# A change to a kernel

A Trainium2 kernel in raw Bass. Each change is traced through the code before it is run; then its result is given, and at the end why.

## The inputs

The reference program's inputs, by name, type and shape:

~~~text
dense_ctx: float32 [1024, 16]
ids: int32 [1024, 32]
tbl_0: float32 [1000, 16]
tbl_1: float32 [1250, 16]
tbl_2: float32 [1000, 16]
tbl_3: float32 [125000, 16]
tbl_4: float32 [1250, 16]
tbl_5: float32 [125000, 16]
tbl_6: float32 [1000, 16]
tbl_7: float32 [1250, 16]
tbl_8: float32 [1250, 16]
tbl_9: float32 [125000, 16]
tbl_10: float32 [12500, 16]
tbl_11: float32 [12500, 16]
tbl_12: float32 [125000, 16]
tbl_13: float32 [1250, 16]
tbl_14: float32 [125000, 16]
tbl_15: float32 [125000, 16]
tbl_16: float32 [12500, 16]
tbl_17: float32 [1250, 16]
tbl_18: float32 [1000, 16]
tbl_19: float32 [12500, 16]
tbl_20: float32 [12500, 16]
tbl_21: float32 [1250, 16]
tbl_22: float32 [1000, 16]
tbl_23: float32 [1250, 16]
tbl_24: float32 [1000, 16]
tbl_25: float32 [1250, 16]
tbl_26: float32 [1000, 16]
tbl_27: float32 [1250, 16]
tbl_28: float32 [12500, 16]
tbl_29: float32 [1250, 16]
tbl_30: float32 [1000, 16]
tbl_31: float32 [1250, 16]
W_top1: float32 [208, 512]
b_top1: float32 [512]
W_top2: float32 [512, 256]
b_top2: float32 [256]
W_top3: float32 [256, 1]
L0_rec_W0: float32 [32, 32, 64]
L0_rec_W1: float32 [32, 64, 64]
L0_rec_W2: float32 [32, 64, 64]
~~~

## The kernel

This version passes the check below. Parts that the changes do not touch are left out, as marked.

~~~python
from contextlib import ExitStack
import numpy as np
import concourse.bass as bass
from concourse import mybir
F32 = mybir.dt.float32
I32 = mybir.dt.int32
BF16 = mybir.dt.bfloat16
ALU = mybir.AluOpType
ACT = mybir.ActivationFunctionType
AX_X = mybir.AxisListType.X
B, M, D = 1024, 32, 16
H = 64
P = 128
NT = B // P
SIDES, BLOCKS, ROWS = 2, 2, 32
COLS = ROWS * D
WIDE = BLOCKS * COLS
TILES = M * H // P
TILES0 = 16 * M // P
F1, F2 = 512, 256
NCTX = 16
PARTS = 3
K3 = H + NCTX
A, Bs = 0, 1
QUADS, Q = 4, 32
SLOTS = M // QUADS
TURNS = 2
V, W, X = range(3)
ROTATIONS = np.array([[1, 2, 3, 4], [6, 9, 11, 14], [12, 13, 15, 16]])
GROUPS = 16
PER_GROUP = P // GROUPS
X_ROWS = M + M // 2
PITCH = B * D + 1088
E_SHIFT = (2, 3)
# ... lines 35 to 37 left out
WRAP = SLOTS
PHASES = [(0, 0, A), (0, 1, A), (0, 0, Bs), (0, 2, A), (0, 1, Bs)]
for _i in range(NT):
    PHASES += [(_i, 2, A)] if _i > 0 else []
    PHASES += [(_i + 1, 0, A)] if _i + 1 < NT else []
    PHASES += [(_i, 2, Bs)]
    if _i + 1 < NT:
        PHASES += [(_i + 1, 0, Bs), (_i + 1, 1, A), (_i + 1, 1, Bs)]
NUMBER = {ph: n for n, ph in enumerate(PHASES)}
def pool_share(i, layer, side):
    if layer == 0:
        return 0
    if i == 0:
        return 4 if (layer, side) == (1, A) else 3
    if i == NT - 1 or (i == NT - 2 and layer == 2):
        return 5
    return {(1, A): 4, (1, Bs): 4, (2, A): 3, (2, Bs): 2}[layer, side]
POOL_AT = {0: (), 2: (5, 10), 3: (4, 8, 11), 4: (3, 6, 9, 11), 5: (2, 4, 6, 8, 10)}
LATE_AT = (5, 7, 9, 11)
def tile_of(turn, slot):
    return turn * SLOTS + slot % 2 * (SLOTS // 2) + slot // 2
def steps_of(i, layer, side):
    if layer == 0:
        return [("dve", tile, bank, sb) for tile, bank, sb in (LAYER0_FIRST if (i, side) == (0, A) else LAYER0)]
    share = pool_share(i, layer, side)
    dve = [("dve", tile_of(turn, s), turn, s) for turn in range(TURNS)
           for s in range(SLOTS - share if turn == 0 else SLOTS)]
    pool = [("pool", tile_of(0, s), 0, s) for s in range(SLOTS - share, SLOTS)]
    out = []
    for k, step in enumerate(dve):
        at = POOL_AT[share] if (i, layer) != (0, 1) or side else LATE_AT
        while pool and at[share - len(pool)] == k:
            out.append(pool.pop(0))
        out.append(step)
    return out
STEPS = [steps_of(*ph) for ph in PHASES]
STEP_ENDS = np.cumsum([len(s) for s in STEPS]).tolist()
DVE_STEPS = [(n, k) for n, s in enumerate(STEPS) for k, step in enumerate(s) if step[0] == "dve"]
POOL_STEPS = [(n, k) for n, s in enumerate(STEPS) for k, step in enumerate(s) if step[0] == "pool"]
DVE_COUNT = {nk: c + 1 for c, nk in enumerate(DVE_STEPS)}
POOL_COUNT = {nk: c + 1 for c, nk in enumerate(POOL_STEPS)}
def step_count(n, k):
    return STEP_ENDS[n] - len(STEPS[n]) + k + 1
def last_use(n, bank):
    return max(DVE_COUNT[n, k] for k, step in enumerate(STEPS[n]) if step[0] == "dve" and step[2] == bank)
def slot_users(i, side, slot, who, count):
    return max([count[n, k] for layer in (1, 2) for n in [NUMBER[i, layer, side]]
                for k, step in enumerate(STEPS[n]) if step[0] == who and step[3] == slot], default=0)
RING, POOL_RING, ACCS, OUTS = 6, 4, 3, 2
IN_PHASE = {(0, 1, A): 0, (0, 2, A): 7, (0, 1, Bs): 7, (0, 2, Bs): 8, (1, 1, A): 5, (1, 1, Bs): 5}
EARLY = 20
def later_gathers():
    queue = [(j, m) for j in range(2, NT) for m in range(M)]
    out = {}
    at = 0
    for i, layer, side in PHASES:
        count = {0: 0, 1: (M - EARLY) // 2, 2: EARLY // 2}[layer]
        count = IN_PHASE.get((i, layer, side), 0 if i == 0 else count)
        out[i, layer, side] = queue[at:at + count]
        at += count
    return out
LATER = later_gathers()
SUM_ROWS = [(layer, side) for layer in range(3) for side in range(SIDES)]
LAST_IN3 = Bs * BLOCKS * ROWS
SUMS = {}
for _n, _ph in enumerate(PHASES[:-1]):
    SUMS.setdefault(next(m for m in range(_n + 1, len(PHASES)) if PHASES[m][1]), []).append(_ph)
def sums_after(n, k):
    at = {1: (8,), 2: (7, 9)}[len(SUMS[n])] if n in SUMS else ()
    return [SUMS[n][at.index(k)]] if k in at else []
SUMMED = [ph for n in sorted(SUMS) for ph in SUMS[n]] + [PHASES[-1]]
H1_AT, H2_AT, Y_AT = (1, Bs, 12), (2, A, 6), (2, A, 13)
PICKED = (((0, 2), (6, 24)), ((18, 22, 26, 30),), ((4, 8), (1,)), ((7, 17, 27),), ((13, 21, 29),), ((23, 25), (31,)))
PICKS = [(0, g) for g in range(6)] + [(1, g) for g in range(4)]
LINES, PER_LINE = 125, (8, 10)
MOST = max(PER_LINE)
WHOLE = 1.5 * 2 ** 23
SPREAD_AT = (0, 1, 2, 3, 0, 1, 4, 4, 4, 4)
ACC_AT = (0, 1, 2, 0, 1, 2, 1, 2, 1, 2)
HOTS = 3
PICKED_EVEN = 3
def earlier_user(banks, q):
    return max([k + 1 for k in range(q) if banks[k] == banks[q]], default=0)
ALL_PICKED = sorted(m for group in PICKED for run in group for m in run)
GATHERED = [[m for m in range(M) if m not in [t for j, g in PICKS if j == i for run in PICKED[g] for t in run]]
            for i in range(NT)]
FIRST_GATHERS = [[m for m in GATHERED[0] if m % 2 == odd] for odd in range(2)]
W0_LOADS = 12
LOADED_BY_ACT = (0, 2, 18, 22, 4, 8, 7, 13, 23, 25)
N_TOP_LOADS = 6
TURNED = ((0, 0, A),)
def build(nc, ids, ctx_t, tables, sel, ident, w0a, w0b, w0d, w1, w2, wt1, bt1, wt2, bt2, wt3, out):
    with ExitStack() as stack:
        def sb(name, shape, dt=F32):
            return stack.enter_context(nc.sbuf_tensor(name, shape, dt))
        def sem(name):
            return stack.enter_context(nc.semaphore(name))
        w0_sb = sb("w0_sb", [P, TILES0, H])
        w0d_sb = sb("w0d_sb", [P, H])
        w1_sb = sb("w1_sb", [P, TILES, H])
        w2_sb = sb("w2_sb", [P, TILES, H])
        wt1_sb = sb("wt1_sb", [P, 2, F1])
        wt2_sb = sb("wt2_sb", [P, F1 // P, F2])
        wt3_sb = sb("wt3_sb", [P, F2 // P])
        bt1_sb = sb("bt1_sb", [P, F1 // P])
        bt2_sb = sb("bt2_sb", [P, F2 // P])
        idx = sb("idx", [P, NT, M], I32)
        emb = sb("emb", [P, 2, M, D])
        x0rep = sb("x0rep", [P, X0_GROUPS, SLOTS, WIDE])
        lay = sb("lay", [P, SIDES, len(E_SHIFT), WIDE])
        squares = sb("squares", [P, SIDES, WIDE])
        xk_copy = sb("xk_copy", [P, SIDES, WIDE])
        z = sb("z", [P, RING, WIDE])
        z_pool = sb("z_pool", [P, POOL_RING, WIDE])
        quotient = sb("quotient", [P, len(PER_LINE), M])
        line = sb("line", [P, 2, len(PER_LINE), M], BF16)
        rest = sb("rest", [P, 2, len(PER_LINE), M])
        count_p = sb("count_p", [P, 1])
        count_j = sb("count_j", [P, MOST])
        ident_f = sb("ident_f", [P, P])
        ident_b = sb("ident_b", [P, P], BF16)
        mask = sb("mask", [P, 2, 4 * MOST])
        select = sb("select", [M // 2, P])
        from_row = sb("from_row", [M // 2, P])
        layer_out = sb("layer_out", [P, OUTS, COLS])
        row_sums = sb("row_sums", [P, 2, len(SUM_ROWS), ROWS])
        in12 = sb("in12", [P, P])
# ... lines 165 to 171 left out
        lines = flat[0:LINES, 0:lines_end].rearrange("p (t c) -> p t c", c=MOST * D)
        hots_end = lines_end + HOTS * COLS
        hots = flat[0:LINES, lines_end:hots_end].rearrange("p (k c) -> p k c", c=COLS)
        chosen = flat[:, hots_end:hots_end + 2 * COLS].rearrange("p (k c) -> p k c", c=COLS)
        def per_line(m):
            return tables[m].shape[0] // LINES
        def of_group(g):
            group = [m for run in PICKED[g] for m in run]
            n = per_line(group[0])
            return group, len(group), n, PER_LINE.index(n)
        w0a_sb, w0b_sb = [z[:, n, 0:TILES0 * H].rearrange("p (t k) -> p t k", t=TILES0) for n in range(2)]
        xk = stack.enter_context(nc.psum_tensor("xk", [P, TURNS, WIDE], F32))
        acc = stack.enter_context(nc.psum_tensor("acc", [P, ACCS, COLS], F32))
        top = stack.enter_context(nc.psum_tensor("top", [P, COLS], F32))
        def spread_bank(q):
            k = SPREAD_AT[q]
            return xk[:, k // 2, k % 2 * COLS:(k % 2 + 1) * COLS] if k < 4 else top
        w0ab_in = sem("w0ab_in")
        w0_summed = sem("w0_summed")
# ... lines 191 to 193 left out
        w0_in = sem("w0_in")
        w1_in = sem("w1_in")
        w2_in = sem("w2_in")
        top_in = sem("top_in")
# ... lines 198 to 225 left out
        xk_ready = [sem(f"xk_ready{turn}") for turn in range(TURNS)]
        half_filled = sem("half_filled")
        z_ready = sem("z_ready")
        z_pool_ready = sem("z_pool_ready")
        step_done = sem("step_done")
        acc_taken = sem("acc_taken")
        reduced = sem("reduced")
        cleared = sem("cleared")
# ... lines 234 to 250 left out
        x0_rows = nc.dram_tensor("x0_rows", (X_ROWS, PITCH), F32)
        w0_twice = nc.dram_tensor("w0_twice", (P // M, 2, M * TILES0 * H), F32).ap()
        w1_wrap = nc.dram_tensor("w1_wrap", (P, WRAP, H), F32)
        w2_wrap = nc.dram_tensor("w2_wrap", (P, WRAP, H), F32)
        block = stack.enter_context(nc.Block())
        def lays_before(i, side):
            return sum((j, 0, side) not in TURNED for j in range(i + 1))
        def copied_before(n):
            return sum(PHASES[m][1] < 2 for m in range(n + 1))
        def load_w0(queue, lo, hi):
            here_by = [0 * ROTATIONS[V], 0 * ROTATIONS[W], ROTATIONS[V], 0 * ROTATIONS[X]]
            there_by = [ROTATIONS[V], ROTATIONS[W], ROTATIONS[W], ROTATIONS[X]]
            for t, q in [divmod(n, P // M) for n in range(lo, hi)]:
                shift = int(there_by[t][q] - here_by[t][q])
                r = (shift - 1) // 2
                first = 0 if shift % 2 == 0 else 1
                start = int(first - here_by[t][q]) % M
                rows = w0_twice[q].rearrange("n (r t k) -> (n r) t k", r=M, t=TILES0)[start:start + M, t, :]
                tiles = w0_sb[r::PER_GROUP, 0:TILES0:TILES0 - 1, :] if shift % 2 == 0 else w0_sb[r::PER_GROUP, 1:3, :]
                queue.dma_start(tiles, rows.rearrange("(g e) k -> g e k", e=2)).then_inc(w0_in, 16)
        def make_wrap(queue, wrap, src, done):
            for at, t in ((0, TILES - WRAP // 2), (WRAP // 2, 0)):
                queue.dma_start(bass.AP(wrap, at * H, [[WRAP * H, P], [1, WRAP // 2 * H]]),
                                src[:, t:t + WRAP // 2, :].rearrange("p t k -> p (t k)")).then_inc(done, 16)
        def save_first(queue, odd):
            queue.wait_ge(gathered_first[odd], 16 * len(FIRST_GATHERS[odd]))
            queue.wait_ge(picked_out, PICKED_EVEN if odd == 0 else len(PICKED))
            for lo, hi, row in ((0, M, odd), (0, X_ROWS - M, M + odd)):
                dst = bass.AP(x0_rows, row * PITCH, [[D, P], [2 * PITCH, (hi - lo) // 2], [1, D]])
                queue.dma_start(dst, emb[:, 0, lo + odd:hi:2, :]).then_inc(saved_first[odd], 16)
        def load_lines(queue, by_act, g):
            for m in of_group(g)[0]:
                if (m in LOADED_BY_ACT) == by_act:
                    queue.dma_start(lines[:, ALL_PICKED.index(m), 0:per_line(m) * D],
                                    tables[m].rearrange("(p j) d -> p (j d)", p=LINES)).then_inc(lines_in[g], 16)
        @block.sync
        def _(sp):
# ... lines 288 to 296 left out
            for g in range(2, len(PICKED)):
                load_lines(sp, False, g)
            make_wrap(sp, w1_wrap, w1, w1_wrap_in)
            sp.dma_start(idx[:, 2:NT, :], ids[2 * P:B, :].rearrange("(t p) m -> p t m", p=P)).then_inc(idx_in, 16)
            def save_x0(i, lo, hi, row, done):
                dst = bass.AP(x0_rows, row * PITCH + i * P * D, [[D, P], [PITCH, hi - lo], [1, D]])
                sp.dma_start(dst, emb[:, i % 2, lo:hi, :]).then_inc(done, 16)
            def columns(i, side):
                return (i * SIDES + side) * WIDE
            def load_lay(i, side, n):
                src = bass.AP(x0_rows, E_SHIFT[n] * PITCH + columns(i, side),
                              [[2 * PITCH, GROUPS], [2 * PITCH, PER_GROUP], [1, WIDE]])
                sp.dma_start(lay[:, side, n, :], src).then_inc(lay_in[side][n], 16)
            def load_rows(i, side):
                if i == 0:
                    sp.wait_ge(cleared, 1)
                sp.dma_start(squares[0:M, side, :],
                             bass.AP(x0_rows, columns(i, side), [[PITCH, M], [1, WIDE]])).then_inc(rows_in[side], 16)
            def load_x0(i, side, slot):
                g = (i * SIDES + side) % X0_GROUPS
                src = bass.AP(x0_rows, slot * PITCH + columns(i, side),
                              [[2 * PITCH, GROUPS], [0, PER_GROUP], [1, WIDE]])
                sp.dma_start(x0rep[:, g, slot, :], src).then_inc(x0_in[g][slot], 16)
            def load_side(i, side):
                if i > 0:
                    sp.wait_ge(step_done, STEP_ENDS[NUMBER[i - 1, 0, side]])
                load_rows(i, side)
                load_lay(i, side, 0)
                if i > 0:
                    load_lay(i, side, 1)
                for slot in range(SLOTS):
                    bi, bs = divmod(i * SIDES + side - X0_GROUPS, SIDES)
                    if bi >= 0:
                        sp.wait_ge(z_ready, slot_users(bi, bs, slot, "dve", DVE_COUNT))
                        used = slot_users(bi, bs, slot, "pool", POOL_COUNT)
                        if used:
# ... lines 333 to 376 left out
        def _(pool):
            def gather(i, m, landed):
                pool.indirect_dma_start(
                    out=emb[:, i % 2, m, :], out_offset=None, in_=tables[m],
                    in_offset=bass.IndirectOffsetOnAxis(ap=idx[:, i, m:m + 1], axis=0),
                ).then_inc(landed, 16)
# ... lines 383 to 397 left out
            def gather_later(j, m):
                if m == 0:
                    if j == 2:
                        pool.wait_ge(idx_in, 16)
                        for odd in range(2):
                            pool.wait_ge(saved_first[odd], 32)
                    else:
                        pool.wait_ge(x0_saved[j % 2], 32 * ((j - 1) // 2))
                gather(j, m, gathered[j % 2])
            for n, (i, layer, side) in enumerate(PHASES):
# ... lines 408 to 412 left out
                for c, k in enumerate(mine):
# ... lines 414 to 419 left out
                    pool.wait_ge(x0_in[g % X0_GROUPS][slot], 16 * (g // X0_GROUPS + 1))
                    pool.wait_ge(xk_copied, copied_before(NUMBER[i, layer - 1, side]))
                    count = POOL_COUNT[n, k]
                    if count > POOL_RING:
                        pool.wait_ge(step_done, step_count(*POOL_STEPS[count - 1 - POOL_RING]))
                    pool.tensor_mul(z_pool[:, (count - 1) % POOL_RING, :], x0rep[:, g % X0_GROUPS, slot, :],
                                    xk_copy[:, side, :]).then_inc(z_pool_ready, 1)
        @block.tensor
        def _(pe):
            halves = [slice(n * H, (n + 1) * H) for n in range(2)]
            def keep_busy(count, at):
                for n in range(2 * count):
                    pe.matmul(at[halves[n % 2], :], w1_sb[:, 0, :],
                              w1_sb[:, 0:COLS // H, :].rearrange("p t k -> p (t k)"), start=True, stop=True)
            def columns_of(m, half):
                return slice(m * P + half * H, m * P + (half + 1) * H)
            def make_h1(i):
# ... lines 437 to 440 left out
                for m in range(F1 // P):
# ... lines 442 to 444 left out
                    for half in range(2):
                        last = pe.matmul(top[halves[half], m * P:(m + 1) * P], wt1_sb[0:K3, 1, columns_of(m, half)],
                                         in3[:], start=False, stop=True)
                last.then_inc(unit_ready, 1)
            def make_h2(i):
                pe.wait_ge(unit_taken, 3 * i + 1)
                for m in range(F2 // P):
                    for k in range(F1 // P):
                        for half in range(2):
                            last = pe.matmul(top[halves[half], m * P:(m + 1) * P], wt2_sb[:, k, columns_of(m, half)],
                                             h1[:, k, :], start=(k == 0), stop=(k == F1 // P - 1))
                last.then_inc(unit_ready, 1)
            def make_y(i):
                pe.wait_ge(unit_taken, 3 * i + 2)
                for k in range(F2 // P):
                    for half in range(2):
                        last = pe.matmul(top[halves[half], 0:1], h2[:, k, halves[half]], wt3_sb[:, k:k + 1],
                                         start=(k == 0), stop=(k == F2 // P - 1))
                last.then_inc(unit_ready, 1)
            def make_last():
                h1_bank = [xk[:, m // 2, m % 2 * COLS:m % 2 * COLS + P] for m in range(F1 // P)]
                h2_bank = [acc[:, (len(PHASES) + m) % ACCS, 0:P] for m in range(F2 // P)]
                pe.wait_ge(last_in12, 1)
                for m in range(F1 // P):
                    for half in range(2):
                        pe.matmul(h1_bank[m][halves[half], :], wt1_sb[:, 0, columns_of(m, half)], in12[:],
                                  start=True, stop=False)
                keep_busy(1, top)
# ... lines 473 to 475 left out
                for m in range(F1 // P):
                    for half in range(2):
                        op = pe.matmul(h1_bank[m][halves[half], :], wt1_sb[0:K3, 1, columns_of(m, half)], in3[:],
                                       start=False, stop=True)
                    op.then_inc(last_h1_made, 1)
                pe.wait_ge(acc_taken, len(PHASES) - 1)
                for k in range(F1 // P):
                    if k % 2 == 0:
                        pe.wait_ge(last_h1_act, k // 2 + 1)
                    else:
                        pe.wait_ge(last_h1_dve, k // 2 + 1)
                    for m in range(F2 // P):
                        for half in range(2):
                            op = pe.matmul(h2_bank[m][halves[half], :], wt2_sb[:, k, columns_of(m, half)], h1[:, k, :],
                                           start=(k == 0), stop=(k == F1 // P - 1))
                        if k == F1 // P - 1:
# ... lines 492 to 496 left out
            def spread_lines(q):
                i, g = PICKS[q]
                group, _, _, kind = of_group(g)
                pe.wait_ge(lines_known, i + 1)
                if earlier_user(SPREAD_AT, q):
                    pe.wait_ge(hot, earlier_user(SPREAD_AT, q))
                for t, m in enumerate(group):
                    op = pe.matmul(spread_bank(q)[0:LINES, t * P:(t + 1) * P],
                                   line[:, i, kind, m:m + 1].to_broadcast([P, LINES]), ident_b[:], start=True, stop=True)
                op.then_inc(spread, 1)
            def pick(q):
                _, g = PICKS[q]
                group, _, n, _ = of_group(g)
                pe.wait_ge(lines_in[g], 16 * len(group))
                pe.wait_ge(hot, q + 1)
                if earlier_user(ACC_AT, q):
                    pe.wait_ge(cleared_out, earlier_user(ACC_AT, q))
                for t, m in enumerate(group):
                    op = pe.matmul(acc[:, ACC_AT[q], t * n * D:(t + 1) * n * D], hots[:, q % HOTS, t * P:(t + 1) * P],
                                   lines[:, ALL_PICKED.index(m), 0:n * D], start=True, stop=True)
                op.then_inc(picked, 1)
            def turn_rows(odd):
                pe.wait_ge(gathered_first[odd], 16 * len(FIRST_GATHERS[odd]))
                pe.wait_ge(picked_out, PICKED_EVEN if odd == 0 else len(PICKED))
                if odd:
                    pe.wait_ge(rows_copied, 1)
                else:
                    pe.wait_ge(hot, 4)
                for d in range(D):
                    op = pe.matmul(xk[0:M // 2, 1, d * BLOCKS * ROWS:(d + 1) * BLOCKS * ROWS], emb[:, 0, odd:M:2, d], ident_f[:, 0:BLOCKS * ROWS],
                                   start=True, stop=True)
                op.then_inc(rows_turned, 1)
            def select_rows(layout):
                pe.wait_ge(rows_copied, layout + 1)
                if layout == 0:
                    pe.wait_ge(hot, 6)
                for c in range(BLOCKS):
                    for half in range(2):
                        op = pe.matmul(xk[halves[half], layout, c * COLS:(c + 1) * COLS], select[:, halves[half]],
                                       lay[0:M // 2, A, layout, c * COLS:(c + 1) * COLS], start=True, stop=True)
                op.then_inc(xk_ready[layout], 1)
            pe.wait_ge(constants, 4)
# ... lines 539 to 562 left out
            for n, (i, layer, side) in enumerate(PHASES):
                w = {0: w0_sb, 1: w1_sb, 2: w2_sb}[layer]
                bank = acc[:, n % ACCS, :]
                if (i, layer, side) == (0, 2, A):
                    pe.wait_ge(w2_in, 16 * 12)
                if n >= ACCS:
                    pe.wait_ge(acc_taken, n - ACCS + 1)
                else:
                    pe.wait_ge(cleared_out, max(q + 1 for q in range(len(PICKS)) if ACC_AT[q] == n))
                if n == 1:
                    pe.wait_ge(w1_in, 16 * 12)
                for k, (who, tile, _, _) in enumerate(STEPS[n]):
                    if i > 0 and (layer, side, k) == H1_AT:
                        make_h1(i - 1)
                    if i > 0 and (layer, side, k) == H2_AT:
                        make_h2(i - 1)
                    if i > 0 and (layer, side, k) == Y_AT:
                        make_y(i - 1)
                    if who == "pool":
                        src = z_pool[:, (POOL_COUNT[n, k] - 1) % POOL_RING, :]
                        pe.wait_ge(z_pool_ready, POOL_COUNT[n, k])
                    else:
                        src = z[:, (DVE_COUNT[n, k] - 1) % RING, :]
                        pe.wait_ge(z_ready, DVE_COUNT[n, k])
                    last = k == len(STEPS[n]) - 1
                    if layer == 0 and last:
                        pe.wait_ge(squares_ready, i * SIDES + side + 1)
                        for c in range(BLOCKS):
                            pe.matmul(bank[c * H:(c + 1) * H, :], w0d_sb[:],
                                      squares[:, side, c * COLS:(c + 1) * COLS],
                                      start=False, stop=False)
                    for c in range(BLOCKS):
                        mm = pe.matmul(bank[c * H:(c + 1) * H, :], w[:, tile, :], src[:, c * COLS:(c + 1) * COLS],
                                       start=(k == 0), stop=last)
                    mm.then_inc(step_done, 1)
            make_last()
        @block.scalar
        def _(act):
            def load_w(dst, src, tiles, done, pieces):
                half = SLOTS // 2
                for turn, lo, hi, h, t in pieces:
                    for odd in range(2):
                        at = turn * SLOTS + odd * half
                        rows = bass.AP(src, ((odd * H + h) * tiles + t) * H,
                                       [[(PER_GROUP * tiles + 1) * H, hi - lo], [tiles * H, PER_GROUP], [1, half * H]])
                        act.dma_start(dst[lo * PER_GROUP:hi * PER_GROUP, at:at + half, :].rearrange("p t k -> p (t k)"),
                                      rows).then_inc(done, 16)
            STRAIGHT = ((0, 0, 8, 0, 0), (0, 8, 12, 0, 8), (1, 0, 4, Q, 0), (1, 4, 12, 0, 4))
            WRAPPED = ((0, 12, 16, Q, 0), (1, 12, 16, 0, 0))
            def copy_rows(odd):
                act.wait_ge(rows_turned, odd + 1)
                act.activation(lay[0:M // 2, A, odd, :].rearrange("p (b d) -> p b d", d=D),
                               xk[0:M // 2, 1, :].rearrange("p (d b) -> p b d", d=D), ACT.Copy).then_inc(rows_copied, 1)
            for g in range(len(PICKED)):
                load_lines(act, True, g)
            act.wait_ge(cleared, 1)
            act.dma_start(w0d_sb[0:M, :], w0d).then_inc(w0d_in, 16)
            act.wait_ge(w0_twice_in, 32)
            load_w0(act, 0, 8)
            copy_rows(0)
            load_w0(act, 8, W0_LOADS)
            load_w(w1_sb, w1.tensor, TILES, w1_in, STRAIGHT[:2])
            save_first(act, 1)
            copy_rows(1)
            load_w(w1_sb, w1.tensor, TILES, w1_in, STRAIGHT[2:])
            def square(i, side):
                act.wait_ge(rows_in[side], 16 * (i + 1))
                of_side = squares[0:M, side, :]
                act.activation(of_side, of_side, ACT.Square).then_inc(squares_ready, 1)
            square(0, A)
            act.wait_ge(w1_wrap_in, 32)
            load_w(w1_sb, w1_wrap, WRAP, w1_in, WRAPPED)
            make_wrap(act, w2_wrap, w2, w2_wrap_in)
            def fill_first(n):
                if PHASES[n] in TURNED:
                    return
                i, layer, side = PHASES[n]
                if layer == 0 and n:
                    square(i, side)
                if n:
                    act.wait_ge(z_ready, last_use(n - 1, 0))
                if layer == 0:
                    act.wait_ge(lay_in[side][0], 16 * lays_before(i, side))
                    src = lay[:, side, 0, :]
                else:
                    act.wait_ge(xk_copied, copied_before(NUMBER[i, layer - 1, side]))
                    src = xk_copy[:, side, :]
                act.activation(xk[:, 0, :], src, ACT.Copy).then_inc(xk_ready[0], 1)
            def fill_first_at_once(n):
                i, layer, side = PHASES[n]
                bank = acc[:, (n - 1) % ACCS, :]
                act.wait_ge(step_done, STEP_ENDS[n - 1])
                for half in range(2):
                    op = act.activation(xk[half * H:(half + 1) * H, 0, 0:COLS], bank[0:H, :], ACT.Relu)
                op.then_inc(xk_ready[0], 1)
            def fill_second(n):
                if PHASES[n] in TURNED:
                    return
                i, layer, side = PHASES[n]
                if n:
                    act.wait_ge(z_ready, last_use(n - 1, 1))
                if layer == 0:
                    act.wait_ge(lay_in[side][1], 16 * lays_before(i, side))
                    act.activation(xk[:, 1, :], lay[:, side, 1, :], ACT.Copy).then_inc(xk_ready[1], 1)
                else:
                    act.wait_ge(xk_copied, copied_before(NUMBER[i, layer - 1, side]))
                    for q in range(QUADS):
                        other = q ^ 1
                        op = act.activation(xk[q * Q:(q + 1) * Q, 1, :],
                                            xk_copy[other * Q:(other + 1) * Q, side, :], ACT.Copy)
                    op.then_inc(xk_ready[1], 1)
            def evacuate(n):
                i, layer, side = PHASES[n]
                bank = acc[:, n % ACCS, :]
                act.wait_ge(step_done, STEP_ENDS[n])
                if n == 0:
                    act.wait_ge(half_filled, 1)
                if layer < 2:
                    for c in range(BLOCKS):
                        for half in range(2):
                            op = act.activation(xk_copy[half * H:(half + 1) * H, side, c * COLS:(c + 1) * COLS],
                                                bank[c * H:(c + 1) * H, :], ACT.Relu)
                    op.then_inc(xk_copied, 1)
                if n >= OUTS:
                    act.wait_ge(reduced, SUMMED.index(PHASES[n - OUTS]) + 1)
                act.activation(layer_out[:, n % OUTS, :], bank, ACT.Relu).then_inc(acc_taken, 1)
            def inputs(i, rows=range(len(SUM_ROWS))):
                if i > 0:
                    act.wait_ge(unit_ready, 3 * (i - 1) + 1)
                for row in rows:
                    layer, side = SUM_ROWS[row]
                    dst = in12[layer * H:(layer + 1) * H, :] if layer < 2 else in3[0:H, :]
                    act.wait_ge(reduced, SUMMED.index((i, layer, side)) + 1)
                    for c in range(BLOCKS):
                        at = (side * BLOCKS + c) * ROWS
                        op = act.activation(dst[:, at:at + ROWS], row_sums[c * H:(c + 1) * H, i % 2, row, :], ACT.Copy)
                if row == len(SUM_ROWS) - 1:
                    op.then_inc(inputs_in, 1)
                elif row == rows[-1]:
                    op.then_inc(last_in12, 1)
            def take_h1(i):
                if i == 0:
                    act.wait_ge(top_in, 16 * N_TOP_LOADS)
                act.wait_ge(unit_ready, 3 * i + 1)
                for m in range(F1 // P):
                    op = act.activation(h1[:, m, :], top[:, m * P:(m + 1) * P], ACT.Relu,
                                        bias=bt1_sb[:, m:m + 1])
                op.then_inc(unit_taken, 1)
            def take_h2(i):
                act.wait_ge(unit_ready, 3 * i + 2)
                for m in range(F2 // P):
                    op = act.activation(h2[:, m, :], top[:, m * P:(m + 1) * P], ACT.Relu,
                                        bias=bt2_sb[:, m:m + 1])
                op.then_inc(unit_taken, 1)
            def take_y(i):
                act.wait_ge(unit_ready, 3 * i + 3)
                if i > 0:
                    act.wait_ge(y_out, 16 * i)
                act.activation(y_sb[:], top[:, 0:1], ACT.Copy).then_inc(unit_taken, 1)
            taken = 0
            for n, (i, layer, side) in enumerate(PHASES):
                short = n > 0 and PHASES[n - 1][1] == 0
                before_top = PHASES[n - 1][0] - 1 if n > 0 and PHASES[n - 1][1:] == H2_AT[:2] else None
                if before_top == -1:
                    before_top = None
                before = n - 1 if not short else 0
                if layer:
                    before = max(before, NUMBER[i, layer - 1, side] + 1)
                if n == 1:
                    fill_first_at_once(n)
                while taken < before:
                    evacuate(taken)
                    taken += 1
                if n != 1:
                    fill_first(n)
                if i > 0 and (layer, side) == (2, A):
                    inputs(i - 1)
                if before_top is not None:
                    take_h2(before_top)
                fill_second(n)
                if n == 1:
                    act.wait_ge(x0_in[0][SLOTS - 1], 16)
                    load_w(w2_sb, w2.tensor, TILES, w2_in, STRAIGHT)
                    act.wait_ge(w2_wrap_in, 32)
                    load_w(w2_sb, w2_wrap, WRAP, w2_in, WRAPPED)
                    act.dma_start(in3[H:K3, :], ctx_t[:, 0:P]).then_inc(ctx_in, 16)
                if short:
                    while taken < n:
                        evacuate(taken)
                        taken += 1
                if (layer, side) == (2, A) and i > 0:
                    take_h1(i - 1)
                if before_top is not None:
                    take_y(before_top)
            while taken < len(PHASES) - 1:
                evacuate(taken)
                taken += 1
            inputs(NT - 1, range(len(SUM_ROWS) - 1))
            bank = acc[:, taken % ACCS, :]
            act.wait_ge(step_done, STEP_ENDS[taken])
            act.wait_ge(reduced, SUMMED.index(PHASES[taken - OUTS]) + 1)
            for n in range(2):
                cols = slice(n * COLS // 2, (n + 1) * COLS // 2)
                act.activation(layer_out[:, taken % OUTS, cols], bank[:, cols], ACT.Relu).then_inc(last_out, 1)
            act.wait_ge(last_summed, 2)
            act.activation(in3[0:H, LAST_IN3:LAST_IN3 + ROWS], row_sums[0:H, (NT - 1) % 2, len(SUM_ROWS) - 1, :], ACT.Copy
                           ).then_inc(last_in3_act, 1)
            for m in range(0, F1 // P, 2):
                act.wait_ge(last_h1_made, m + 1)
                act.activation(h1[:, m, :], xk[:, m // 2, 0:P], ACT.Relu, bias=bt1_sb[:, m:m + 1]
                               ).then_inc(last_h1_act, 1)
            act.wait_ge(last_h2_made, 1)
            act.activation(h2[:, 0, :], acc[:, len(PHASES) % ACCS, 0:P], ACT.Relu, bias=bt2_sb[:, 0:1]
                           ).then_inc(last_h2_act, 1)
            act.wait_ge(last_y_made, 1)
            act.activation(y_last[:], top[0:1, 0:P], ACT.Copy).then_inc(last_y_taken, 1)
        @block.vector
        def _(dve):
# ... lines 781 to 801 left out
            def find_lines(q):
                _, count, _, _ = of_group(PICKS[q][1])
                dve.wait_ge(spread, q + 1)
                if q >= HOTS:
                    dve.wait_ge(picked, q - HOTS + 1)
                dve.tensor_scalar(hots[:, q % HOTS, 0:count * P], spread_bank(q)[0:LINES, 0:count * P],
                                  count_p[0:LINES, 0:1], None, ALU.is_equal).then_inc(hot, 1)
            def run_of(tile, m):
                return tile[:, m[0]:m[-1] + 1:m[1] - m[0] if len(m) > 1 else 1]
            def find_rows(q):
                i, g = PICKS[q]
                _, _, n, kind = of_group(g)
                dve.wait_ge(rests_known, i + 1)
                at = 0
                for run in PICKED[g]:
                    shape = [P, len(run), n]
                    op = dve.tensor_tensor(mask[:, q % 2, at * n:(at + len(run)) * n].rearrange("p (t j) -> p t j", j=n),
                                           run_of(rest[:, i, kind], run).unsqueeze(2).to_broadcast(shape),
                                           count_j[:, 0:n].unsqueeze(1).to_broadcast(shape), ALU.is_equal)
                    at += len(run)
                op.then_inc(masked, 1)
            def clear_others(q):
                _, count, n, _ = of_group(PICKS[q][1])
                dve.wait_ge(picked, q + 1)
                dve.wait_ge(masked, q + 1)
                wide = count * n * D
                dve.tensor_tensor(chosen[:, q % 2, 0:wide].rearrange("p (r d) -> p r d", d=D),
                                  acc[:, ACC_AT[q], 0:wide].rearrange("p (r d) -> p r d", d=D),
                                  mask[:, q % 2, 0:count * n].unsqueeze(2).to_broadcast([P, count * n, D]), ALU.mult
                                  ).then_inc(cleared_out, 1)
            def take_rows(q):
                i, g = PICKS[q]
                _, count, n, _ = of_group(g)
                dve.wait_ge(cleared_out, q + 1)
                rows = chosen[:, q % 2, 0:count * n * D].rearrange("p (t j d) -> p t d j", j=n, d=D)
                at = 0
                for run in PICKED[g]:
                    op = dve.tensor_reduce(run_of(emb[:, i], run), rows[:, at:at + len(run)], AX_X, ALU.add)
                    at += len(run)
                op.then_inc(picked_out, 1)
            def pick_rows(q):
                clear_others(q)
                if q + 1 < len(PICKS):
                    find_rows(q + 1)
                if q + 2 < len(PICKS):
                    find_lines(q + 2)
                take_rows(q)
            dve.wait_ge(idx_first_in, 16)
            split_ids(0)
            find_lines(0)
            find_rows(0)
            find_lines(1)
            dve.wait_ge(w0ab_in, 32)
            dve.tensor_add(w0a_sb[:, 0:TILES0 - 1, :], w0a_sb[:, 0:TILES0 - 1, :], w0b_sb[:, 0:TILES0 - 1, :]
                           ).then_inc(w0_summed, 1)
            last = P - M
            dve.tensor_add(w0a_sb[0:last, TILES0 - 1, :], w0a_sb[0:last, TILES0 - 1, :],
                           w0b_sb[0:last, TILES0 - 1, :]).then_inc(w0_summed, 1)
            for q in range(7):
                if q == 3:
                    dve.wait_ge(idx_second_in, 16)
                    split_ids(1)
                pick_rows(q)
            dve.wait_ge(w0_twice_in, 32)
            between = {(0, 1): 7, (1, 0): 8, (1, 4): 9}
            def sum_over_d(phase):
                i, layer, side = phase
                n = NUMBER[phase]
                dve.wait_ge(acc_taken, n + 1)
                dve.tensor_reduce(row_sums[:, i % 2, SUM_ROWS.index((layer, side)), :],
                                  layer_out[:, n % OUTS, :].rearrange("p (b d) -> p b d", d=D), AX_X, ALU.add
                                  ).then_inc(reduced, 1)
            for n, (i, layer, side) in enumerate(PHASES):
                g = i * SIDES + side
                filled = [False, False]
                if n == 1:
                    pick_rows(between[1, 0])
                    dve.wait_ge(step_done, STEP_ENDS[0])
                    for half in range(2):
                        op = dve.tensor_single_scalar(xk[half * H:(half + 1) * H, 0, COLS:WIDE], acc[H:P, 0, :], 0.0, ALU.max)
                    op.then_inc(half_filled, 1)
                    dve.wait_ge(half_filled, 1)
                mine = [(k, step) for k, step in enumerate(STEPS[n]) if step[0] == "dve"]
                for c, (k, (_, _, bank, other)) in enumerate(mine):
                    count = DVE_COUNT[n, k]
                    if (n, k) in between and (n, k) != (1, 0):
                        pick_rows(between[n, k])
                    if count > RING:
                        dve.wait_ge(step_done, step_count(*DVE_STEPS[count - 1 - RING]))
                    if not filled[bank]:
                        dve.wait_ge(xk_ready[bank], n + 1)
                        filled[bank] = True
                    if layer < 2:
                        dve.wait_ge(x0_in[g % X0_GROUPS][other], 16 * (g // X0_GROUPS + 1))
                    src = x0rep[:, g % X0_GROUPS, other, :]
                    dve.tensor_mul(z[:, (count - 1) % RING, :], xk[:, bank, :], src).then_inc(z_ready, 1)
                    for phase in sums_after(n, c):
                        sum_over_d(phase)
            n = len(PHASES) - 1
            sums = row_sums[:, (NT - 1) % 2, len(SUM_ROWS) - 1, :]
            for half in range(2):
                dve.wait_ge(last_out, half + 1)
                rows = layer_out[:, n % OUTS, half * COLS // 2:(half + 1) * COLS // 2]
                dve.tensor_reduce(sums[:, half * ROWS // 2:(half + 1) * ROWS // 2],
                                  rows.rearrange("p (b d) -> p b d", d=D), AX_X, ALU.add).then_inc(last_summed, 1)
            dve.wait_ge(last_summed, 2)
            dve.tensor_copy(in3[0:H, LAST_IN3 + ROWS:LAST_IN3 + 2 * ROWS], sums[H:P, :]).then_inc(last_in3_dve, 1)
            for m in range(1, F1 // P, 2):
                dve.wait_ge(last_h1_made, m + 1)
                dve.tensor_scalar(h1[:, m, :], xk[:, m // 2, COLS:COLS + P], bt1_sb[:, m:m + 1], 0.0, ALU.add, ALU.max
                                  ).then_inc(last_h1_dve, 1)
            dve.wait_ge(last_h2_made, 2)
            dve.tensor_scalar(h2[:, 1, :], acc[:, (len(PHASES) + 1) % ACCS, 0:P], bt2_sb[:, 1:2], 0.0, ALU.add, ALU.max
                              ).then_inc(last_h2_dve, 1)
def kernel(**inputs):
# ... lines 917 to 920 left out
    row = np.arange(M)
    pick = np.zeros((M, TILES + 1 + len(ROTATIONS), P), np.float32)
    for p in range(P):
        for t in range(TILES):
            pick[2 * t + p // H, t, p] = 1
        pick[p % M, TILES, p] = 1
        for r in range(len(ROTATIONS)):
            pick[(p + ROTATIONS[r, p // M]) % M, TILES + 1 + r, p] = 1
    sel = np.concatenate([pick] * PARTS).astype(ml_dtypes.bfloat16)
    here_by = np.stack([0 * ROTATIONS[V], 0 * ROTATIONS[W], ROTATIONS[V], 0 * ROTATIONS[X]])
    there_by = ROTATIONS[[V, W, W, X]]
    assert sorted((there_by - here_by).ravel()) == list(range(1, 17)) and (there_by - here_by)[-1, -1] == 16
    here = (row + here_by[:, :, None]) % M
    there = (row + there_by[:, :, None]) % M
    w0 = f["L0_rec_W0"]
    as_w0 = lambda w: np.ascontiguousarray(w.reshape(TILES0, P, H).transpose(1, 0, 2))
    as_w = lambda w: np.ascontiguousarray(w.reshape(TILES, P, H).transpose(1, 0, 2))
    arrays = {
        "ids": f["ids"],
# ... lines 940 to 945 left out
        "w0d": np.ascontiguousarray(w0[row, row]),
        "w1": as_w(f["L0_rec_W1"]),
        "w2": as_w(f["L0_rec_W2"]),
        "wt1": f["W_top1"],
# ... lines 950 to 955 left out
    ap = {n: nc.dram_tensor(n, a.shape, mybir.dt.from_np(a.dtype), kind="ExternalInput").ap()
          for n, a in arrays.items()}
    out = nc.dram_tensor("y", (NT, P), F32, kind="ExternalOutput").ap()
    build(nc, ap["ids"], ap["ctx_t"], [ap[f"tbl_{m}"] for m in range(M)], ap["sel"], ap["ident"], ap["w0a"],
          ap["w0b"], ap["w0d"], ap["w1"], ap["w2"], ap["wt1"], ap["bt1"], ap["wt2"], ap["bt2"], ap["wt3"], out)
    r = run_bass_kernel_spmd(nc, [arrays], core_ids=[0])
    return r.results[0]["y"].reshape(B, 1)
~~~

## The check

Each version is built for the chip and then run in the instruction-level simulator with its race detector on. The run must end, and the outputs must be finite and agree with the reference within bounds. A version can fail by a data race, a semaphore race, a deadlock, NaN or inf, wrong values, a read of memory that it has not written, or a refusal by the build. The simulator fills memory that was never written with NaN and refuses most reads of bytes that still belong to an earlier tile. The race detector takes semaphore waits and drains, with what follows from them, as order. Queue order serves between TensorE's matmuls and transposes, except in the row-tile case below; on another engine it does not order a compute instruction's write after an earlier compute instruction's read, whatever the distance. It also counts as data races, when nothing orders them, two engines on one PSUM bank and 32-partition quadrant, reads included; two matmuls from different row tiles of one tiling mode into one bank and quadrant; and two Pool instructions in which different Q7 cores both read or both write the same 16 partitions, the cores being counted from each operand's start partition. A wait on an engine's compute instruction covers its earlier compute instructions. Most reads of SBUF or PSUM bytes last written under another tensor's name are refused, padding included.

## Change 1, to the kernel above

~~~diff
--- before.py
+++ after.py
@@ -126,6 +126,7 @@
 LOADED_BY_ACT = (0, 2, 18, 22, 4, 8, 7, 13, 23, 25)
 N_TOP_LOADS = 6
 TURNED = ((0, 0, A),)
+AT_ONCE = {NUMBER[i, layer, side]: NUMBER[i, layer - 1, side] for i, layer, side in ((0, 1, A), (0, 2, A), (0, 2, Bs))}
 def build(nc, ids, ctx_t, tables, sel, ident, w0a, w0b, w0d, w1, w2, wt1, bt1, wt2, bt2, wt3, out):
     with ExitStack() as stack:
         def sb(name, shape, dt=F32):
@@ -621,10 +622,9 @@
             load_w0(act, 0, 8)
             copy_rows(0)
             load_w0(act, 8, W0_LOADS)
-            load_w(w1_sb, w1.tensor, TILES, w1_in, STRAIGHT[:2])
             save_first(act, 1)
             copy_rows(1)
-            load_w(w1_sb, w1.tensor, TILES, w1_in, STRAIGHT[2:])
+            load_w(w1_sb, w1.tensor, TILES, w1_in, STRAIGHT)
             def square(i, side):
                 act.wait_ge(rows_in[side], 16 * (i + 1))
                 of_side = squares[0:M, side, :]
@@ -649,9 +649,10 @@
                     src = xk_copy[:, side, :]
                 act.activation(xk[:, 0, :], src, ACT.Copy).then_inc(xk_ready[0], 1)
             def fill_first_at_once(n):
-                i, layer, side = PHASES[n]
-                bank = acc[:, (n - 1) % ACCS, :]
-                act.wait_ge(step_done, STEP_ENDS[n - 1])
+                made = AT_ONCE[n]
+                bank = acc[:, made % ACCS, :]
+                act.wait_ge(step_done, STEP_ENDS[made])
+                act.wait_ge(z_ready, last_use(n - 1, 0))
                 for half in range(2):
                     op = act.activation(xk[half * H:(half + 1) * H, 0, 0:COLS], bank[0:H, :], ACT.Relu)
                 op.then_inc(xk_ready[0], 1)
@@ -671,21 +672,26 @@
                         op = act.activation(xk[q * Q:(q + 1) * Q, 1, :],
                                             xk_copy[other * Q:(other + 1) * Q, side, :], ACT.Copy)
                     op.then_inc(xk_ready[1], 1)
-            def evacuate(n):
+            HALVED = sorted(AT_ONCE.values())
+            def keep(n):
                 i, layer, side = PHASES[n]
                 bank = acc[:, n % ACCS, :]
                 act.wait_ge(step_done, STEP_ENDS[n])
-                if n == 0:
-                    act.wait_ge(half_filled, 1)
+                if n in HALVED:
+                    act.wait_ge(half_filled, HALVED.index(n) + 1)
                 if layer < 2:
                     for c in range(BLOCKS):
                         for half in range(2):
                             op = act.activation(xk_copy[half * H:(half + 1) * H, side, c * COLS:(c + 1) * COLS],
                                                 bank[c * H:(c + 1) * H, :], ACT.Relu)
                     op.then_inc(xk_copied, 1)
+            def give_out(n):
                 if n >= OUTS:
                     act.wait_ge(reduced, SUMMED.index(PHASES[n - OUTS]) + 1)
-                act.activation(layer_out[:, n % OUTS, :], bank, ACT.Relu).then_inc(acc_taken, 1)
+                act.activation(layer_out[:, n % OUTS, :], acc[:, n % ACCS, :], ACT.Relu).then_inc(acc_taken, 1)
+            def evacuate(n):
+                keep(n)
+                give_out(n)
             def inputs(i, rows=range(len(SUM_ROWS))):
                 if i > 0:
                     act.wait_ge(unit_ready, 3 * (i - 1) + 1)
@@ -728,18 +734,27 @@
                 before = n - 1 if not short else 0
                 if layer:
                     before = max(before, NUMBER[i, layer - 1, side] + 1)
-                if n == 1:
-                    fill_first_at_once(n)
-                while taken < before:
+                late = n > 1 and n in AT_ONCE
+                while taken < (before - 1 if late else 0):
                     evacuate(taken)
                     taken += 1
-                if n != 1:
+                if n in AT_ONCE:
+                    fill_first_at_once(n)
+                if late:
+                    keep(taken)
+                while taken < before and not late:
+                    evacuate(taken)
+                    taken += 1
+                if n not in AT_ONCE:
                     fill_first(n)
                 if i > 0 and (layer, side) == (2, A):
                     inputs(i - 1)
                 if before_top is not None:
                     take_h2(before_top)
                 fill_second(n)
+                if late:
+                    give_out(taken)
+                    taken += 1
                 if n == 1:
                     act.wait_ge(x0_in[0][SLOTS - 1], 16)
                     load_w(w2_sb, w2.tensor, TILES, w2_in, STRAIGHT)
@@ -876,11 +891,15 @@
                 filled = [False, False]
                 if n == 1:
                     pick_rows(between[1, 0])
-                    dve.wait_ge(step_done, STEP_ENDS[0])
+                if n in AT_ONCE:
+                    made = AT_ONCE[n]
+                    dve.wait_ge(step_done, STEP_ENDS[made])
+                    dve.wait_ge(z_ready, last_use(n - 1, 0))
                     for half in range(2):
-                        op = dve.tensor_single_scalar(xk[half * H:(half + 1) * H, 0, COLS:WIDE], acc[H:P, 0, :], 0.0, ALU.max)
+                        op = dve.tensor_single_scalar(xk[half * H:(half + 1) * H, 0, COLS:WIDE], acc[H:P, made % ACCS, :], 0.0, ALU.max)
                     op.then_inc(half_filled, 1)
-                    dve.wait_ge(half_filled, 1)
+                    halves = sorted(AT_ONCE).index(n) + 1
+                    dve.wait_ge(half_filled, halves)
                 mine = [(k, step) for k, step in enumerate(STEPS[n]) if step[0] == "dve"]
                 for c, (k, (_, _, bank, other)) in enumerate(mine):
                     count = DVE_COUNT[n, k]
~~~

### Trace

1. Hunks in order.
 - New module dict `AT_ONCE`, keyed by phase and giving the producing phase.
 - The two `load_w(w1_sb, ...)` calls become one after `copy_rows(1)` (w1_sb, w1_in).
 - `fill_first_at_once` takes any keyed phase: acc bank `made % ACCS`, xk turn 0 columns 0:512, a new z_ready wait, xk_ready[0].
 - `evacuate` is split into `keep` (xk_copy, half_filled, xk_copied) and `give_out` (layer_out, reduced, acc_taken).
 - The ACT loop gains `late`.
 - The DVE block gains the fill at three phases: xk turn 0 columns 512:1024, half_filled.

2. Numbers. PHASES begins 0 (0,0,A), 1 (0,1,A), 2 (0,0,Bs), 3 (0,2,A), 4 (0,1,Bs), 5 (1,0,A), 6 (0,2,Bs), 7 (1,0,Bs), 8 (1,1,A). So `AT_ONCE` is {1:0, 3:1, 6:4}, HALVED is [0,1,4], and the sorted keys are [1,3,6]. The producers' acc banks are 0, 1 and 1. Both index lookups give 1, 2, 3 in the same order, so `HALVED.index(n) + 1` in `keep` matches the DVE's half_filled count.

3. The w1 move. STRAIGHT is 4 pieces with two DMAs each, so 8; WRAPPED gives 4. The printed wait `pe.wait_ge(w1_in, 16 * 12)` still meets 192. Could `copy_rows(1)` now wait on something that needs w1? It waits rows_turned 2, from `turn_rows(1)`, which waits gathered_first, picked_out and rows_copied 1. None of the printed lines there wait on w1. The PE's lines 539 to 562 are left out, so an early reader of w1_sb there cannot be seen. Among the printed lines the move only shifts issue time.

4. ACT loop, n=1. short is true, before = max(0, 0+1) = 1, and late is false because n is not above 1. The first while has bound 0. `fill_first_at_once(1)` runs with made 0, then `evacuate(0)`, then `fill_second(1)`: the former order, plus a z_ready wait for last_use(0,0). The DVE issued those multiplies in phase 0, before its phase-1 fill, so that wait is met.

5. ACT loop, n=2: before 1, taken 1, so no evacuation; then `fill_first(2)` and `fill_second(2)`. At n=3 short is true, before = max(0, 2) = 2, late is true, and the first while has bound 1 with taken 1, so it does nothing. The order is then fill(3) from acc bank 1, `keep(1)`, `fill_second(3)`, `give_out(1)`, taken 2, and `evacuate(2)` through the short loop. The phase handed to `keep(taken)` is 1, which equals made.

6. n=4: before 3, taken 3. n=5: before 4, so `evacuate(3)`. n=6: before = max(0, 5) = 5, bound 4, taken 4. Fill from bank 4 % 3 = 1, `keep(4)`, `fill_second(6)`, `give_out(4)`, `evacuate(5)`. n=7: before 6, taken 6. From there no phase is keyed, the first while has bound 0, the second is the former loop, and the end of the loop is unchanged. Each phase is evacuated once, in order.

7. xk_copied order: keep 0, 1, 2, 4 give 1, 2, 3, 4. `fill_second(3)` wants copied_before(1) = 2 and `fill_second(6)` wants copied_before(4) = 4. Both come from the `keep` just before them on ACT. Pool steps of phases 3 and 6 wait on the same values. Does `keep(1)` overwrite xk_copy side A under a reader from phase 1? It waits step_done STEP_ENDS[1]; Pool reads feed z_pool and then PE steps, and ACT's own read feeds xk_ready[1], DVE, z and PE. All of these lie behind that wait. The same chain serves `keep(4)` for side Bs.

8. Is the fill the right data? `keep` gives xk_copy rows 0:64 and 64:128, column block c, the Relu of bank rows c*64:(c+1)*64. The old `fill_first` copied that whole to turn 0. Now ACT writes block 0 from `bank[0:H, :]` into both halves, and the DVE writes block 1 from `acc[H:P, made % ACCS, :]` with max 0. The values are the same and every column is covered.

9. PSUM conflicts. A turn of xk is 1024 fp32, two 2 KiB banks. ACT writes columns 0:512 and the DVE 512:1024, so the banks differ. On acc bank 1, ACT reads partitions 0:63 and the DVE 64:127. The Trainium skill's PSUM page says different quadrants of one bank may be accessed together. `keep(1)` then reads all 128 partitions, so could it meet the DVE read? `act.wait_ge(half_filled, HALVED.index(n) + 1)` holds it until the second DVE half has finished. `give_out` follows on ACT after that wait.

10. The PE's reuse of bank 1. Phase 4 waits acc_taken 4-3+1 = 2, raised by `give_out(1)`, which is behind half_filled 2 and covers ACT's earlier reads. Phase 7 waits acc_taken 5, from `give_out(4)`, behind half_filled 3. Meanwhile the PE may run phases 2 and 3 in banks 2 and 0, or 5 and 6 in banks 2 and 0: disjoint from bank 1.

11. xk hazards. The DVE fill at n=3 overwrites columns that ACT wrote in `fill_first(2)`; the DVE waited xk_ready[0] ≥ 3 in phase 2, and the new `dve.wait_ge(z_ready, last_use(n - 1, 0))` orders its own earlier reads. This matters because queue order alone does not order a write after a read on the DVE. ACT has the same z_ready wait. Before reading, the DVE waits half_filled and xk_ready[0] ≥ 4. ACT raises xk_ready[0] once per phase still, so phase 6 sees 7. `fill_first(4)`, which rewrites both banks, waits last_use(3,0), a multiply after the DVE fill.

12. Deadlock question: does `keep(1)`, waiting for half_filled 2, stop the DVE from reaching n=3? The DVE needs phase 2 finished, which wants both phase-2 fills (issued at n=2), x0_in and step_done of the PE. PE phase 2 wants cleared_out only. Inside phase 3 the sums run after c=7 and c=9, waiting acc_taken 2 and 3. `give_out(1)` stands behind `fill_second(3)`, which wants z_ready last_use(2,1), already issued. `give_out(2)` wants reduced 1, done in phase 1.

13. Phase 6 likewise: `keep(4)` wants half_filled 3, and the DVE's phase 5 needs fills issued at n=5. `give_out(4)` wants reduced 3 (phase 2, summed in phase 3); `evacuate(5)` wants reduced 4 (phase 3, summed in phase 4). The DVE's phase-6 sums of 4 and 5 wait acc_taken 5 and 6. No cycle appears.

14. Legality: the new DVE op takes one fp32 PSUM input and a fp32 PSUM output at partition starts 0 and 64, and ACT does likewise, within the skill's PSUM rule of 4-byte writes and at most one PSUM tensor input for VectorE. Nothing unwritten is read: acc bank 1 holds phase 1's or phase 4's finished sums.

15. Weighing. The riskiest new access is the DVE read of acc rows 64:128 in bank 1 beside ACT's whole-bank `keep` and the PE's reuse. `act.wait_ge(half_filled, HALVED.index(n) + 1)` closes it, with acc_taken raised behind it. What remains unseen is the left-out PE start-up around w1. The forecast is a pass.

Verdict before the run: it passes the check (chance of passing: 90 in 100).

### Result

The version passed the check.

## Why change 1 passed

A near version failed with a data race:

~~~text
PsumBankConflict: PSUM bank conflict (core 0): Activation READ(acc) and the earlier DVE READ(acc) both use PSUM bank 4, partitions 64-95, and nothing orders them: the earlier instruction is DVE instruction #74 and engine Activation is only synchronized with DVE instructions through #68.
Prior Instruction I-5084 : DVE TensorScalarPtr out=[dt.float32@xk_set+131584:[[2048, 64], [1, 512]]] in=[dt.float32@acc_set+98304:[[1536, 64], [1, 512]], 0] op0=AluOpType.max reverse0=False op1=AluOpType.bypass reverse1=False apply_transpose=False is_tensor_scalar_addr=False is_scalar_tensor_tensor=False is_tensor_tensor_scan=False negate_second_output=False  update:S[half_filled]++1
[cut]
~~~

From that version to this one:

~~~diff
--- before.py
+++ after.py
@@ -678,4 +678,6 @@
                 bank = acc[:, n % ACCS, :]
                 act.wait_ge(step_done, STEP_ENDS[n])
+                if n in HALVED:
+                    act.wait_ge(half_filled, HALVED.index(n) + 1)
                 if layer < 2:
                     for c in range(BLOCKS):
@@ -687,6 +689,4 @@
                 if n >= OUTS:
                     act.wait_ge(reduced, SUMMED.index(PHASES[n - OUTS]) + 1)
-                if n in HALVED:
-                    act.wait_ge(half_filled, HALVED.index(n) + 1)
                 act.activation(layer_out[:, n % OUTS, :], acc[:, n % ACCS, :], ACT.Relu).then_inc(acc_taken, 1)
             def evacuate(n):
~~~

The tightest place is one acc bank read by two engines. At a phase in `AT_ONCE`, the DVE reads rows 64 to 127 (`acc[H:P, made % ACCS, :]`) while ACT's `fill_first_at_once` reads only rows 0 to 63, so their quadrants differ. `keep` then reads the whole bank, its c = 1 copies reading rows 64 to 127. `act.wait_ge(half_filled, HALVED.index(n) + 1)` at the head of `keep` holds ACT until both DVE halves have finished.

The near version had that wait in `give_out`, after the xk_copy reads. Its message names a DVE read at `acc_set+98304`, which is 64 × 1536, so row 64 of acc slot 0. The output, `xk_set+131584`, is 64 × 2048 + 512: the second half of the fill for phase 1 from phase 0. The unnamed Activation reader is likely a c = 1 copy of `keep(0)`. ACT was synchronized with the DVE through #68 only, and the DVE read is #74.

The rule is in the check's text and on the skill's PSUM page: two engines on one bank and quadrant collide, reads included. The page measured ScalarE-read with VectorE-read raising the error on trn2. The original kernel had `act.wait_ge(half_filled, 1)` ahead of the same copies for phase 0.

The trace in hindsight. The forecast was right. Step 9 decided it, by naming the wait in `keep` before the whole-bank read; it worked the case on acc bank 1, while the near version's message fell on slot 0, which the same line covers.

Step 11 is false in "ACT raises xk_ready[0] once per phase still": `fill_first` returns for phase 0, which is in `TURNED`, and `select_rows` on the PE gives that increment. The totals of 4 and 7 stand.

Step 12 is false in "PE phase 2 wants cleared_out only": the PE also waits z_ready and squares_ready 2, the latter from `square(i, side)` in `fill_first(2)`.

Step 3 left the PE's start-up lines open; the pass settles that for the simulator. A chip run: not run.

To carry over. When an evacuation is split into parts and another engine reads the same PSUM bank and quadrant, check that the wait on that engine stands before the first part that reads those partitions, not only before the last.
